# A change to a kernel

A Trainium2 kernel in raw Bass. Each change is traced through the code before it is run; then its result is given, and at the end why.

## The inputs

The reference program's inputs, by name, type and shape:

~~~text
L0_attn_x: float32 [1, 2048, 512]
L0_attn_Win: float32 [64, 512]
L0_attn_bin: float32 [64]
L0_attn_ln1_w: float32 [4, 64]
L0_attn_ln1_b: float32 [4, 64]
L0_attn_phz_re: float32 [4, 64]
L0_attn_phz_im: float32 [4, 64]
L0_attn_lc_re: float32 [4, 64]
L0_attn_lc_im: float32 [4, 64]
L0_attn_sc_lin: float32 [4, 64]
L0_attn_ln2_w: float32 [4, 64]
L0_attn_ln2_b: float32 [4, 64]
L0_attn_W1: float32 [4, 256, 64]
L0_attn_b1: float32 [4, 256]
L0_attn_W2: float32 [4, 64, 256]
L0_attn_b2: float32 [4, 64]
L0_attn_lnl_w: float32 [64]
L0_attn_lnl_b: float32 [64]
L0_attn_Wout: float32 [512, 64]
L0_attn_bout: float32 [512]
L0_ffn_codebook: float32 [8192, 8]
L0_ffn_idx_gate: int32 [1376, 64]
L0_ffn_idx_up: int32 [1376, 64]
L0_ffn_idx_down: int32 [512, 172]
~~~

## The kernel

This version passes the check below. Parts that the changes do not touch are left out, as marked.

~~~python
from contextlib import ExitStack
import numpy as np
import concourse.bass as bass
from concourse import mybir
F32 = mybir.dt.float32
F32R = mybir.dt.float32r
I32 = mybir.dt.int32
U16 = mybir.dt.uint16
ALU = mybir.AluOpType
ACT = mybir.ActivationFunctionType
P = 128
EPS = 1e-5
TINY = 1e-30
LN1_W, LN1_B, SC_LIN, LN2_W, LN2_B, B2, PHZ_RE, PHZ_IM, LC_RE, LC_IM, B1 = range(11)
PER_LAYER = 12
COS_C, SIN_C, DECAY, STATE0, B1P = 12, 13, 14, 15, 16
LAYER_COLS = 18
def build(nc, a, out):
    L, D = a["L0_attn_ln1_w"].shape
    T, V = a["L0_attn_x"].shape[1:]
    FF = a["L0_attn_W1"].shape[1]
    CB, CS = a["L0_ffn_codebook"].shape
    INNER = a["L0_ffn_idx_gate"].shape[0]
    C = 512
    NC = T // C
    NT = T // P
    TPC = C // P
    KT = V // P
    FK = FF // P
    FULL = INNER // P
    REST = INNER - FULL * P
    JG = V // CS
    JD = P // CS
    JH = JG // 2
    JP = JG + JH
    GROUPS = JP // JD
    QUADS = JP // 4
    TILES = FULL + 1
    PICKED = TILES - 1
    LOW = 512
    LT = LOW // P
    HIGH = CB // LOW
    SHARES = (6, 4)
    TURN_DOWN = (10, 5)
    FIRST_DOWN = 7
    AHEAD = 4
    NL = L * PER_LAYER
    LNL_W, LNL_B, BIN, ROWS = NL, NL + 1, NL + 2, NL + 3
# ... lines 49 to 52 left out
    parts = nc.dram_tensor("index_parts", (PICKED, 2, JP, P), U16).ap()
    with ctx:
        def sb(name, shape, dt=F32, where=ctx):
            return where.enter_context(nc.sbuf_tensor(name, shape, dt))
        def sem(name):
            return ctx.enter_context(nc.semaphore(name))
        bank = [ctx.enter_context(nc.psum_tensor(f"bank{i}", [P, 512], F32)) for i in range(8)]
# ... lines 60 to 65 left out
        idx_down = [sb(f"idx_down{b}", [P, KT, JD], I32) for b in range(2)]
        stage_more = sb("stage_more", [P, JP * CS])
        idx_more = sb("idx_more", [P, JP], I32)
        stats = sb("stats", [P, NT, 6])
# ... lines 70 to 72 left out
        eps = sb("eps", [P, 1])
        book = [sb(f"book{p}", [P, LT, CS * HIGH], F32R) for p in range(2)]
        adder = sb("adder", [P, 2 * P - CS], F32R)
        low_of = sb("low_of", [P, LT])
        high_of = sb("high_of", [P, 1])
        with attn_ctx:
            def at(name, shape, dt=F32):
                return sb(name, shape, dt, attn_ctx)
# ... lines 81 to 87 left out
            woutt = at("woutt", [D + 1, V])
            book_in = at("book_in", [P, HIGH, LT, CS])
            adder_in = at("adder_in", [P, 2 * P - CS])
            iota_low = at("iota_low", [P, LT], I32)
            iota_m = at("iota_m", [P, 1], I32)
            parts_t = at("parts_t", [JP, PICKED, 2, P], U16)
            rows = at("rows", [ROWS, P])
            cols = at("cols", [P, L, LAYER_COLS])
            last_cols = at("last_cols", [P, 3])
            lay = at("lay", [P, LAYER_COLS])
# ... lines 98 to 131 left out
        act_lo = sb("act_lo", [P, 2, T], F32R)
        one_hot = [sb(f"one_hot{b}", [P, LT, 4 * P], F32R) for b in range(2)]
        chosen = [sb(f"chosen{b}", [P, 2, 4 * P], F32R) for b in range(2)]
        bc = [sb(f"bc{b}", [P, 2, 4 * P], U16) for b in range(4)]
        sem_names = """gate_index_in0 gate_index_in1 down_index_in0 down_index_in1 gate_in0 gate_in1 down_in0 down_in1
            x_in0 x_in1 x_in2 x_in3 rows_in w_in bout_in consts_made masks_made turned_w turned_x x_kept h_made bout_made
            cols_made phase_sqrt phase_tanh q_made mag_made link b1_sum b1_made tables_made layer_cols w_copied
            centred squared averaged rooted normed silu_made rotated scanned damped mixed h_mid normed2
            spread ff_made ff_back last_normed attn_out x_added aggregated rstd_made shift_made x1_made x1_turned x1_hi x1_lo
            turned_stage w_hi w_lo gate_made up_made gate_silu product act_hi_made act_lo_made
            down_made down_added out_normed stored h_sum book_in idx_in idx_cleared idx_split parts_turned
            parts_kept parts_out bc_in0 bc_in1 bc_in2 bc_in3 one_hot_made candidates chosen_made more_in idx_more_in more_turned more_hi more_lo summed picked_kept iotas_made book_made w_kept eps_made means_made bout_sum
            stage_claimed spread_claimed rows_claimed lay_kept turn_begun turned_back stats_made""".split()
        s = {n: sem(n) for n in sem_names}
        ROW_DMAS = 10 + FK + 3
        block = ctx.enter_context(nc.Block())
        @block.sync
        def _(sp):
# ... lines 150 to 152 left out
            def gate_index(b, k, waited):
                if waited is not None:
                    sp.wait_ge(s[f"gate_in{b}"], waited * (16 * JH))
                    sp.sem_inc(s["rows_claimed"], 1)
                sp.dma_start(idx_gate[b][:, :], ig[bass.ds(k * P, P), JH:JG]).then_inc(s[f"gate_index_in{b}"], 16)
            def down_index(b, k, waited):
                if waited is not None:
                    sp.wait_ge(s[f"down_in{b}"], waited * (16 * KT * JD))
                    sp.sem_inc(s["rows_claimed"], 1)
                sp.dma_start(idx_down[b][:, :, :], idn[:, :, bass.ds(k * JD, JD)]).then_inc(s[f"down_index_in{b}"], 16)
            def spread_parts(n, slots):
                for slot in slots:
                    sp.wait_ge(s["chosen_made"], n * QUADS + slot - 3 + AHEAD)
                    sp.sem_inc(s["spread_claimed"], 1)
                    src = parts[bass.ds(n, 1), :, 4 * slot:4 * slot + 4, :].rearrange("o m j p -> o m (j p)").to_broadcast([P, 2, 4 * P])
                    sp.dma_start(bc[slot % 4][:, :, :], src).then_inc(s[f"bc_in{slot % 4}"], 16)
# ... lines 169 to 172 left out
            for n, name in enumerate(per_layer):
                sp.dma_start(rows[n:NL:PER_LAYER, :].rearrange("l (o d) -> l o d", o=2),
                             a[name].rearrange("l (o d) -> l o d", o=1).to_broadcast([L, 2, D])).then_inc(s["rows_in"], 16)
            for k in range(FK):
                sp.dma_start(rows[B1 + k:NL:PER_LAYER, :], a["L0_attn_b1"][:, k * P:(k + 1) * P]).then_inc(s["rows_in"], 16)
            for n, name in ((LNL_W, "L0_attn_lnl_w"), (LNL_B, "L0_attn_lnl_b"), (BIN, "L0_attn_bin")):
                sp.dma_start(rows[n:n + 1, :].rearrange("r (o d) -> r o d", o=2),
                             a[name].rearrange("(r o d) -> r o d", r=1, o=1).to_broadcast([1, 2, D])).then_inc(s["rows_in"], 16)
            sp.dma_start(picked_idx[:, 0:PICKED - 1, 0:JG], iu[P:last, :].rearrange("(k p) j -> p k j", p=P)).then_inc(s["idx_in"], 16)
            sp.dma_start(picked_idx[:, 0:PICKED - 1, JG:JP], ig[P:last, 0:JH].rearrange("(k p) j -> p k j", p=P)).then_inc(s["idx_in"], 16)
            for b in range(2):
                gate_index(b, b, None)
                down_index(b, b, None)
            sp.wait_ge(s["idx_cleared"], 1)
            sp.dma_start(picked_idx[0:REST, PICKED - 1, 0:JG], iu[last:INNER, :]).then_inc(s["idx_in"], 16)
            sp.dma_start(picked_idx[0:REST, PICKED - 1, JG:JP], ig[last:INNER, 0:JH]).then_inc(s["idx_in"], 16)
            for half in range(2):
                sp.dma_start(book_in[:, 8 * half:8 * half + 8, :, :],
                             a["L0_ffn_codebook"][half * CB // 2:(half + 1) * CB // 2, :].rearrange("(h k p) e -> p h k e", k=LT, p=P)
                             ).then_inc(s["book_in"], 16)
            for k in range(PICKED):
                sp.wait_ge(s["parts_kept"], k + 1)
                sp.dma_start(parts[k].rearrange("m j p -> j m p"), parts_t[:, k, :, :]).then_inc(s["parts_out"], 16)
            sp.wait_ge(s["parts_out"], 16 * PICKED)
            sp.wait_ge(s["x1_lo"], NT)
            with sp.Fori(0, FULL // 2 - 1) as i:
                for b in range(2):
                    turned = TURN_DOWN[b] + 5
                    spread_parts(2 * i + b, range(4))
                    gate_index(b, 2 * i + 2 + b, i + 1)
                    spread_parts(2 * i + b, range(4, turned))
                    down_index(b, 2 * i + 2 + b, i + 1)
                    spread_parts(2 * i + b, range(turned, QUADS))
            spread_parts(PICKED - 2, range(4))
            sp.wait_ge(s["gate_in0"], (FULL // 2) * (16 * JH))
            sp.dma_start(idx_gate[0][0:REST, :], ig[last:INNER, JH:JG]).then_inc(s["gate_index_in0"], 16)
            spread_parts(PICKED - 2, range(4, TURN_DOWN[0] + 5))
            sp.wait_ge(s["down_in0"], (FULL // 2) * (16 * KT * JD))
            sp.dma_start(idx_down[0][:, :, 0:REST // CS], idn[:, :, FULL * JD:]).then_inc(s["down_index_in0"], 16)
            spread_parts(PICKED - 2, range(TURN_DOWN[0] + 5, QUADS))
            spread_parts(PICKED - 1, range(QUADS))
            for t in range(NT):
                sp.wait_ge(s["out_normed"], t + 1)
                sp.dma_start(y_out[:, t, :], x[:, t, :]).then_inc(s["stored"], 16)
            sp.wait_ge(s["stored"], 16 * NT)
        @block.gpsimd
        def _(pool):
            pool.memset(ident[:, :], 0.0).then_inc(s["consts_made"], 1)
            pool.memset(perm[:, :], 0.0).then_inc(s["consts_made"], 1)
            pool.memset(dup_ident[:, :], 0.0).then_inc(s["consts_made"], 1)
            pool.wait_ge(s["consts_made"], 3)
            pool.affine_select(out=ident[:, :], in_=ident[:, :], compare_op=ALU.not_equal, fill=1.0, base=0,
                               pattern=[[-1, P]], channel_multiplier=1).then_inc(s["masks_made"], 1)
            for base, m in ((-D, perm), (D, perm), (0, dup_ident), (-D, dup_ident)):
                if base == D or (base == -D and m is dup_ident):
                    pool.wait_ge(s["masks_made"], 2 if m is perm else 4)
                pool.affine_select(out=m[:, :], in_=m[:, :], compare_op=ALU.not_equal, fill=1.0, base=base,
                                   pattern=[[-1, m.shape[1]]], channel_multiplier=1).then_inc(s["masks_made"], 1)
            pool.memset(adder_in[:, :], 0.0).then_inc(s["consts_made"], 1)
            pool.wait_ge(s["consts_made"], 4)
            block8 = adder_in[:, P - CS:P]
            pool.memset(block8, 1.0).then_inc(s["consts_made"], 1)
            pool.iota(iota_low[:, :], pattern=[[P, LT]], base=0, channel_multiplier=1).then_inc(s["iotas_made"], 1)
            pool.iota(iota_m[:, :], pattern=[[0, 1]], base=0, channel_multiplier=1).then_inc(s["iotas_made"], 1)
            pool.wait_ge(s["consts_made"], 5)
            pool.affine_select(out=block8, in_=block8, compare_op=ALU.is_ge, fill=0.0, base=0,
                               pattern=[[-HIGH, CS]], channel_multiplier=1).then_inc(s["masks_made"], 1)
            pool.wait_ge(s["masks_made"], 6)
            pool.affine_select(out=block8, in_=block8, compare_op=ALU.is_ge, fill=0.0, base=HIGH - 1,
                               pattern=[[HIGH, CS]], channel_multiplier=-1).then_inc(s["masks_made"], 1)
            def gather(dst, idx, sm):
                pool.indirect_dma_start(dst, None, a["L0_ffn_codebook"],
                                        bass.IndirectOffsetOnAxis(ap=idx, axis=0)).then_inc(sm, 16)
            def gather_gate(b, n):
                for j in range(JH):
                    gather(stage_gate[b][0:n, j * CS:(j + 1) * CS], idx_gate[b][0:n, j:j + 1], s[f"gate_in{b}"])
            def gather_down(b, jd):
                for q in range(KT):
                    for j in range(jd):
                        gather(stage_down[b][:, q, j * CS:(j + 1) * CS], idx_down[b][:, q, j:j + 1], s[f"down_in{b}"])
            def may_gather(index_in, arrived, turned):
                pool.wait_ge(s[index_in], arrived)
                pool.wait_ge(s["turned_stage"], turned)
                pool.sem_inc(s["stage_claimed"], 1)
            pool.wait_ge(s["idx_more_in"], 32)
            for j in range(JP):
                gather(stage_more[:, j * CS:(j + 1) * CS], idx_more[:, j:j + 1], s["more_in"])
            with pool.Fori(0, FULL // 2) as i:
                for b in range(2):
                    k = 2 * i + b
                    k = 2 * i + b
                    may_gather(f"gate_index_in{b}", i * 16 + 16, 2 * k - 3 + AHEAD)
                    gather_gate(b, P)
                    may_gather(f"down_index_in{b}", i * 16 + 16, 2 * k - 2 + AHEAD)
                    gather_down(b, JD)
            may_gather("gate_index_in0", (FULL // 2) * 16 + 16, 2 * FULL - 3 + AHEAD)
            gather_gate(0, REST)
            may_gather("down_index_in0", (FULL // 2) * 16 + 16, 2 * FULL - 2 + AHEAD)
            gather_down(0, REST // CS)
        @block.scalar
        def _(act):
            for c in range(NC):
                act.dma_start(x[:, c * TPC:(c + 1) * TPC, :], x_in[:, c * TPC:(c + 1) * TPC, :]).then_inc(s[f"x_in{c}"], 16)
            act.dma_start(win_in[:, :], a["L0_attn_Win"]).then_inc(s["w_in"], 16)
            act.dma_start(w1_in[:, :, :], a["L0_attn_W1"].rearrange("l (k p) d -> p (l k) d", p=P)).then_inc(s["w_in"], 16)
            act.dma_start(w2_in[:, :, :], a["L0_attn_W2"].rearrange("l d f -> d l f")).then_inc(s["w_in"], 16)
            act.dma_start(wout_in[:, :, :], a["L0_attn_Wout"].rearrange("(k p) d -> p k d", p=P)).then_inc(s["w_in"], 16)
            act.dma_start(bout_row[:, :], a["L0_attn_bout"].rearrange("(o v) -> o v", o=1)).then_inc(s["bout_in"], 16)
            def keep_x(t):
                act.wait_ge(s["turned_x"], t + 1)
                c = t // TPC
                if c >= 2:
                    act.wait_ge(s["h_sum"], c - 1)
                act.activation(xt[:, c % 2 * 2:c % 2 * 2 + 2, :, (t % TPC) * P:(t % TPC + 1) * P],
                               bank[4 + t % 4][:, :].rearrange("p (a b n) -> p a b n", a=2, b=2), ACT.Copy).then_inc(s["x_kept"], 1)
            def keep_h(c):
                act.wait_ge(s["h_sum"], c + 1)
                act.activation(h[:, c * C:(c + 1) * C], bank[c][0:D, :], ACT.Identity, bias=last_cols[0:D, 2:3]).then_inc(s["h_made"], 1)
            for t in range(TPC):
                keep_x(t)
            act.wait_ge(s["q_made"], 1)
            act.activation(small[:, 8, :], small[:, 7, :], ACT.Sqrt).then_inc(s["phase_sqrt"], 1)
            for t in range(TPC, 2 * TPC):
                keep_x(t)
            act.wait_ge(s["mag_made"], 1)
            act.activation(cols[:, :, DECAY], small[:, 9, :], ACT.Tanh).then_inc(s["phase_tanh"], 1)
            act.wait_ge(s["cols_made"], 1)
            keep_h(0)
            for c in range(2, NC):
                for t in range(c * TPC, (c + 1) * TPC):
                    keep_x(t)
                keep_h(c - 1)
            keep_h(NC - 1)
            for k in range(PICKED):
                act.wait_ge(s["parts_turned"], k + 1)
                act.activation(parts_t[:, k, :, :], bank[4 + k % 4][0:JP, 0:2 * P].rearrange("j (m p) -> j m p", m=2),
                               ACT.Copy).then_inc(s["parts_kept"], 1)
            def root(dst, src):
                return act.activation(dst, src, ACT.Abs_reciprocal_sqrt, bias=eps[0:dst.shape[0], :])
            act.wait_ge(s["eps_made"], 1)
            with act.Fori(0, L) as l:
                act.wait_ge(s["h_made"], l * NC + NC)
                act.wait_ge(s["w_kept"], 5)
                act.activation(w1t[:, :], w1t_all[:, bass.ds(l, 1), :].rearrange("d o f -> d (o f)"), ACT.Copy).then_inc(s["w_copied"], 1)
                act.activation(w2t[:, :, :].rearrange("p k d -> p (k d)"),
                               w2t_all[:, bass.ds(l, 1), :, :].rearrange("p o k d -> p (o k d)"), ACT.Copy).then_inc(s["w_copied"], 1)
                for c in range(NC):
                    act.wait_ge(s["centred"], l * 2 * NC + c + 1)
                    act.activation(sq[:, c, :], bank[c][:, :], ACT.Square).then_inc(s["squared"], 1)
                for c in range(NC):
                    act.wait_ge(s["averaged"], l * 2 * NC + c + 1)
                    root(rs[:, c, :], bank[4 + c][:, :]).then_inc(s["rooted"], 1)
                act.wait_ge(s["layer_cols"], l + 1)
                for c in range(NC):
                    act.wait_ge(s["normed"], l * NC + c + 1)
                    act.activation(sq[:, c, :], xn[:, c, :], ACT.Silu, bias=lay[:, LN1_B:LN1_B + 1],
                                   scale=lay[:, LN1_W:LN1_W + 1]).then_inc(s["silu_made"], 1)
                for c in range(NC):
                    act.wait_ge(s["centred"], l * 2 * NC + NC + c + 1)
                    act.activation(sq[0:D, c, :], bank[4 + c][0:D, :], ACT.Square).then_inc(s["squared"], 1)
                for c in range(NC):
                    act.wait_ge(s["averaged"], l * 2 * NC + NC + c + 1)
                    root(rs[0:D, c, :], bank[c][0:D, :]).then_inc(s["rooted"], 1)
                for c in range(NC):
                    act.wait_ge(s["spread"], l * NC + c + 1)
                    for k in range(FK):
                        last = act.activation(ff[:, c, k, :], bank[4 * k + c][:, :], ACT.Silu, bias=lay[:, B1P + k:B1P + k + 1])
                    last.then_inc(s["ff_made"], 1)
            for c in range(NC):
                act.wait_ge(s["centred"], L * 2 * NC + c + 1)
                act.activation(sq[0:D, c, :], bank[c][0:D, :], ACT.Square).then_inc(s["squared"], 1)
            for c in range(NC):
                act.wait_ge(s["averaged"], L * 2 * NC + c + 1)
                root(rs[0:D, c, :], bank[4 + c][0:D, :]).then_inc(s["rooted"], 1)
            def keep_x1(t):
                act.wait_ge(s["x1_turned"], t + 1)
                act.activation(x1t_hi[:, :, t * P:(t + 1) * P], bank[4 + t % 4][:, :].rearrange("p (k n) -> p k n", k=KT),
                               ACT.Copy).then_inc(s["x1_hi"], 1)
            def normalize(t, shifted, signal):
                act.wait_ge(s["shift_made"], shifted)
                act.activation(x[:, t, :], x[:, t, :], ACT.Identity, bias=shift[:, t:t + 1], scale=rstd[:, t:t + 1]).then_inc(s[signal], 1)
            for t in range(NT + 2):
                if t < NT:
                    act.wait_ge(s["aggregated"], t + 1)
                    root(rstd[:, t:t + 1], mv[:, t, 1:2]).then_inc(s["rstd_made"], 1)
                if 1 <= t <= NT:
                    normalize(t - 1, t, "x1_made")
                if t >= 2:
                    keep_x1(t - 2)
            def keep_picked(b, n, g):
                act.wait_ge(s["summed"], n * QUADS + 4 * g + 4 + AHEAD)
                w, q = (wu[b], g) if g < KT else (wg[b], g - KT)
                act.activation(w[:, :, q, :], bank[3][:, 0:2 * P].rearrange("p (m n) -> p m n", m=2), ACT.Copy).then_inc(s["picked_kept"], 1)
            def gate_hi(b, k, n):
                act.wait_ge(s["turned_stage"], 2 * k + 1 + AHEAD)
                act.activation(wg[b][:, 0, 2:KT, 0:n], bank[0][:, 0:2 * P].rearrange("p (k n) -> p k n", k=2)[:, :, 0:n],
                               ACT.Copy).then_inc(s["w_hi"], 1)
            def down_hi(b, k, n):
                act.wait_ge(s["turned_stage"], 2 * k + 2 + AHEAD)
                act.activation(wd[b][0:n, 0, :], bank[2][0:n, :], ACT.Copy).then_inc(s["w_hi"], 1)
            def silu(b, k, n, c):
                act.wait_ge(s["gate_made"], NC * k + c + 1)
                act.wait_ge(s["act_lo_made"], NC * k + c - 1 + AHEAD)
                act.activation(prod[0:n, c % 2, :], bank[0][0:n, :], ACT.Silu).then_inc(s["gate_silu"], 1)
            def product_hi(b, k, n, c):
                act.wait_ge(s["product"], NC * k + c + 1 + AHEAD)
                act.activation(act_hi[0:n, b, c * C:(c + 1) * C], prod[0:n, c % 2, :], ACT.Copy).then_inc(s["act_hi_made"], 1)
# ... lines 380 to 402 left out
            def out_roots(c):
                act.wait_ge(s["aggregated"], NT + (c + 1) * TPC)
                tiles = slice(c * TPC, (c + 1) * TPC)
                root(rstd[:, tiles], mv[:, tiles, 1:2].rearrange("p t o -> p (t o)")).then_inc(s["rstd_made"], 1)
# ... lines 407 to 420 left out
        def _(pe):
            def mm(dst, lhs, rhs, start=True, stop=True):
                return pe.matmul(dst, lhs, rhs, start=start, stop=stop)
            pe.sem_inc(s["turned_stage"], AHEAD)
            pe.wait_ge(s["masks_made"], 1)
            pe.wait_ge(s["rows_in"], 16 * ROW_DMAS)
            pe.transpose(bank[0][:, 0:ROWS], rows[:, :], ident[0:ROWS, 0:ROWS]).then_inc(s["turned_w"], 1)
            def turn_x(t):
                if t % TPC == 0:
                    pe.wait_ge(s[f"x_in{t // TPC}"], 16)
                if t >= 4:
                    pe.wait_ge(s["x_kept"], t - 3)
                for k in range(KT):
                    last = pe.transpose(bank[4 + t % 4][:, k * P:(k + 1) * P], x[:, t, k * P:(k + 1) * P], ident[:, :])
                last.then_inc(s["turned_x"], 1)
            def h_in(c):
                pe.wait_ge(s["x_kept"], (c + 1) * TPC)
                if c == 0:
                    pe.wait_ge(s["w_kept"], 5)
                    pe.wait_ge(s["b1_made"], 1)
                for k in range(KT):
                    last = mm(bank[c][0:D, :], wint[:, k, :], xt[:, c % 2 * 2 + k // 2, k % 2, :], k == 0, k == KT - 1)
                last.then_inc(s["h_sum"], 1)
# ... lines 444 to 465 left out
            for m in range(L * FK):
                last = mm(bank[0][:, m:m + 1], w1t_all[:, m // FK, (m % FK) * P:(m % FK + 1) * P], cols[0:D, m // FK, LN2_B:LN2_B + 1])
            last.then_inc(s["b1_sum"], 1)
            mm(bank[3][0:1, :], last_cols[0:D, 1:2], woutt[0:D, :]).then_inc(s["bout_sum"], 1)
# ... lines 470 to 525 left out
            def turn_x1(t):
                pe.wait_ge(s["x1_made"], t + 1)
                if t >= 4:
                    pe.wait_ge(s["x1_lo"], t - 3)
                for k in range(KT):
                    last = pe.transpose(bank[4 + t % 4][:, k * P:(k + 1) * P], x[:, t, k * P:(k + 1) * P], ident[:, :])
                last.then_inc(s["x1_turned"], 1)
# ... lines 533 to 540 left out
            def exact3(dst, w, v, start, stop):
                mm(dst, w[0], v[0], start, False)
                mm(dst, w[0], v[1], False, False)
                return mm(dst, w[1], v[0], False, stop)
            def candidates(n, slot):
                pe.wait_ge(s["one_hot_made"], n * QUADS + slot + 1)
                pe.wait_ge(s["chosen_made"], n * QUADS + slot - 1 + AHEAD)
                for m in range(2):
                    for q in range(LT):
                        last = mm(bank[4 + 2 * (slot % 2) + m][:, :], book[m][:, q, :], one_hot[slot % 2][:, q, :], q == 0, q == LT - 1)
                last.then_inc(s["candidates"], 1)
            def add_up(n, slot):
                pe.wait_ge(s["chosen_made"], n * QUADS + slot + 1 + AHEAD)
                if slot % 4 == 0:
                    pe.wait_ge(s["picked_kept"], n * GROUPS + slot // 4 + AHEAD)
                for jj in range(4):
                    j = slot % 4 * 4 + jj
                    last = mm(bank[3][:, 0:2 * P].rearrange("p (m n) -> p m n", m=2), adder[:, P - CS - CS * j:2 * P - CS - CS * j],
                              chosen[slot % 2][:, :, jj * P:(jj + 1) * P], j == 0, j == JD - 1)
                last.then_inc(s["summed"], 1)
            def turn_gate(b, i, k, n):
                pe.wait_ge(s["gate_silu"], NC * k + AHEAD)
                pe.wait_ge(s[f"gate_in{b}"], i * (16 * JH) + 16 * JH)
                for q in range(2):
                    last = pe.transpose(bank[0][:, q * P:q * P + n], stage_gate[b][0:n, q * P:(q + 1) * P], ident[0:n, 0:n])
                last.then_inc(s["turned_stage"], 1)
            def turn_down(b, i, n):
                if b == 0:
                    pe.wait_ge(s["down_added"], NT * i + AHEAD)
                pe.wait_ge(s[f"down_in{b}"], i * (16 * KT * JD) + 16 * KT * (n // CS))
                for q in range(KT):
                    last = pe.transpose(bank[2][0:n, q * P:(q + 1) * P], stage_down[b][:, q, 0:n], ident[:, :])
                last.then_inc(s["turned_stage"], 1)
# ... lines 574 to 641 left out
        def _(v):
            chained = [0]
            def link(ins):
                chained[0] += 1
                ins.then_inc(s["link"], 1)
                v.wait_ge(s["link"], chained[0])
            def tt(o, x0, x1, op):
                return v.tensor_tensor(o, x0, x1, op)
            v.sem_inc(s["act_lo_made"], AHEAD)
            v.sem_inc(s["product"], AHEAD)
            v.sem_inc(s["down_added"], AHEAD)
            v.memset(picked_idx[REST:P, PICKED - 1, :], 0).then_inc(s["idx_cleared"], 1)
            v.memset(eps[:, :], EPS).then_inc(s["eps_made"], 1)
            v.memset(mean_p[:, :], 1.0 / P).then_inc(s["means_made"], 1)
            v.memset(mean_d[:, :], 1.0 / D).then_inc(s["means_made"], 1)
            v.memset(hn[D:D + 1, :], 1.0)
            v.memset(sgn[0:D, :], 1.0)
            v.memset(sgn[D:P, :], -1.0)
            v.memset(tab[0:D, :, 0:1], 1.0)
            v.memset(tab[D:P, :, 0:1], 0.0)
            v.memset(tabq[0:D, :, 0:1], 0.0)
            link(v.memset(tabq[D:P, :, 0:1], 1.0))
            v.wait_ge(s["masks_made"], 5)
            v.tensor_scalar(centre[:, 0:D], ident[0:D, 0:D], -1.0 / D, None, ALU.add)
            v.tensor_scalar(centre[:, D:P], ident[0:D, 0:D], -1.0 / D, None, ALU.add).then_inc(s["means_made"], 1)
            v.wait_ge(s["turned_w"], 1)
            v.tensor_copy(cols[:, :, 0:PER_LAYER], bank[0][:, 0:NL].rearrange("p (l k) -> p l k", l=L))
            v.tensor_copy(last_cols[:, :], bank[0][:, NL:ROWS]).then_inc(s["cols_made"], 1)
            v.wait_ge(s["cols_made"], 1)
            re, im = cols[:, :, PHZ_RE], cols[:, :, PHZ_IM]
            S = [small[:, n, :] for n in range(12)]
            v.scalar_tensor_tensor(S[0], re, -1.0, re, ALU.mult, ALU.max)
            link(v.scalar_tensor_tensor(S[1], im, -1.0, im, ALU.mult, ALU.max))
            link(tt(S[2], S[0], S[1], ALU.max))
            v.tensor_scalar(S[0], S[2], TINY, None, ALU.max)
            v.tensor_scalar(S[3], S[2], TINY, None, ALU.is_ge)
            link(v.tensor_scalar(S[4], S[2], TINY, None, ALU.is_lt))
            link(v.reciprocal(S[1], S[0]))
            v.tensor_tensor(S[5], re, S[1], ALU.mult)
            link(v.tensor_tensor(S[6], im, S[1], ALU.mult))
            link(tt(S[0], S[5], S[3], ALU.mult))
            v.tensor_tensor(S[6], S[6], S[3], ALU.mult)
            link(tt(S[5], S[0], S[4], ALU.add))
            v.tensor_tensor(S[0], S[5], S[5], ALU.mult)
            link(tt(S[1], S[6], S[6], ALU.mult))
            tt(S[7], S[0], S[1], ALU.add).then_inc(s["q_made"], 1)
            v.wait_ge(s["idx_in"], 64)
            link(v.tensor_scalar(low_i, high_i, LOW - 1, None, ALU.bitwise_and))
            v.tensor_copy(low_f, low_i)
            link(v.tensor_scalar(high_i, high_i, LOW.bit_length() - 1, None, ALU.logical_shift_right))
            v.tensor_copy(high_f, high_i).then_inc(s["idx_split"], 1)
            v.wait_ge(s["turned_w"], 2)
            v.tensor_copy(w1t_all[:, 0:2, :].rearrange("d l f -> d (l f)"), bank[1][0:D, :]).then_inc(s["w_kept"], 1)
            v.wait_ge(s["turned_w"], 3)
            v.tensor_copy(w1t_all[:, 2:4, :].rearrange("d l f -> d (l f)"), bank[2][0:D, :]).then_inc(s["w_kept"], 1)
            v.wait_ge(s["turned_w"], 4)
            v.tensor_copy(w2t_all[:, :, :, :].rearrange("p l k d -> p (l k d)"), bank[3][:, :]).then_inc(s["w_kept"], 1)
            v.wait_ge(s["turned_w"], 5)
            v.tensor_copy(wint[:, :, :].rearrange("p k d -> p (k d)"), bank[1][:, 0:KT * D]).then_inc(s["w_kept"], 1)
            v.wait_ge(s["turned_w"], 6)
            v.tensor_copy(woutt[0:D, :], bank[2][0:D, :]).then_inc(s["w_kept"], 1)
            v.wait_ge(s["phase_sqrt"], 1)
            tt(S[9], S[2], S[8], ALU.mult).then_inc(s["mag_made"], 1)
            link(v.reciprocal(S[3], S[8]))
            def unit(k, x0, y0):
                tt(S[0], x0, x0, ALU.mult)
                link(tt(S[1], y0, y0, ALU.mult))
                link(tt(S[4], S[0], S[1], ALU.add))
                link(v.tensor_scalar(S[0], S[4], -0.5, 1.5, ALU.mult, ALU.add))
                tt(cosp[:, :, k], x0, S[0], ALU.mult)
                link(tt(sinp[:, :, k], y0, S[0], ALU.mult))
            tt(S[10], S[5], S[3], ALU.mult)
            link(tt(S[11], S[6], S[3], ALU.mult))
            unit(0, S[10], S[11])
            v.wait_ge(s["b1_sum"], 1)
            v.tensor_tensor(cols[:, :, B1P:B1P + FK], cols[:, :, B1:B1 + FK], bank[0][:, 0:L * FK].rearrange("p (l k) -> p l k", l=L),
                            ALU.add).then_inc(s["b1_made"], 1)
            v.wait_ge(s["bout_sum"], 1)
            v.wait_ge(s["bout_in"], 16)
            tt(woutt[D:D + 1, :], bank[3][0:1, :], bout_row[:, :], ALU.add).then_inc(s["bout_made"], 1)
            for k in range(9):
                w = 1 << k
                cw = cosp[:, :, k:k + 1].to_broadcast([P, L, w])
                sw = sinp[:, :, k:k + 1].to_broadcast([P, L, w])
                old, new = slice(0, w), slice(w, 2 * w)
                ta, tb = tmp[:, :, 0:w], tmp[:, :, C // 2:C // 2 + w]
                tt(ta, tab[:, :, old], cw, ALU.mult)
                link(tt(tb, tabq[:, :, old], sw, ALU.mult))
                link(tt(tab[:, :, new], ta, tb, ALU.subtract))
                if k < 8:
                    tt(ta, tab[:, :, old], sw, ALU.mult)
                    link(tt(tb, tabq[:, :, old], cw, ALU.mult))
                    tt(tabq[:, :, new], ta, tb, ALU.add)
                tt(S[0], cosp[:, :, k], cosp[:, :, k], ALU.mult)
                tt(S[1], sinp[:, :, k], sinp[:, :, k], ALU.mult)
                link(v.scalar_tensor_tensor(S[11], cosp[:, :, k], 2.0, sinp[:, :, k], ALU.mult, ALU.mult))
                link(tt(S[10], S[0], S[1], ALU.subtract))
                unit(k + 1, S[10], S[11])
            sg = sgn[:, 0:1].to_broadcast([P, L])
            v.tensor_copy(cols[:, :, COS_C], cosp[:, :, 9])
            tt(cols[:, :, SIN_C], sinp[:, :, 9], sg, ALU.mult)
            tt(S[0], cols[:, :, LC_RE], tab[:, :, 1], ALU.mult)
            link(tt(S[1], cols[:, :, LC_IM], tabq[:, :, 1], ALU.mult))
            link(tt(S[4], S[0], S[1], ALU.subtract))
            tt(cols[:, :, STATE0], S[4], sg, ALU.mult)
            v.wait_ge(s["iotas_made"], 2)
            v.wait_ge(s["masks_made"], 7)
            v.wait_ge(s["book_in"], 32)
            v.tensor_copy(low_of[:, :], iota_low[:, :])
            link(v.tensor_scalar(iota_m[:, :], iota_m[:, :], HIGH - 1, None, ALU.bitwise_and))
            v.tensor_copy(high_of[:, :], iota_m[:, :])
            v.tensor_copy(adder[:, :], adder_in[:, :])
            for q in range(LT):
                link(v.tensor_copy(book[0][:, q, :].rearrange("p (e h) -> p h e", e=CS), book_in[:, :, q, :]))
                tt(book[1][:, q, :].rearrange("p (e h) -> p h e", e=CS), book_in[:, :, q, :],
                   book[0][:, q, :].rearrange("p (e h) -> p h e", e=CS).bitcast(F32), ALU.subtract).then_inc(s["book_made"], 1)
            v.wait_ge(s["b1_made"], 1)
            v.wait_ge(s["phase_tanh"], 1)
            with v.Fori(0, L) as l:
                v.wait_ge(s["h_made"], l * NC + NC)
                v.tensor_copy(tab_l[:, :], tab[:, bass.ds(l, 1), :].rearrange("p o c -> p (o c)"))
                v.tensor_copy(lay[:, :], cols[:, bass.ds(l, 1), :].rearrange("p o c -> p (o c)")).then_inc(s["lay_kept"], 1)
                v.wait_ge(s["lay_kept"], l + 1)
                v.tensor_scalar(turn_a[:, :], perm[:, :], lay[:, SIN_C:SIN_C + 1], None, ALU.mult).then_inc(s["turn_begun"], 1)
                v.tensor_scalar(scale_add[:, :], dup_ident[:, :], lay[:, SC_LIN:SC_LIN + 1], None, ALU.mult)
                v.wait_ge(s["turn_begun"], l + 1)
                v.scalar_tensor_tensor(turn[:, :], ident[:, :], lay[:, COS_C:COS_C + 1], turn_a[:, :], ALU.mult, ALU.add
                                       ).then_inc(s["layer_cols"], 1)
                for c in range(NC):
                    v.wait_ge(s["rooted"], l * 2 * NC + c + 1)
                    tt(xn[:, c, :], bank[c][:, :], rs[:, c, :], ALU.mult).then_inc(s["normed"], 1)
                for c in range(NC):
                    v.wait_ge(s["silu_made"], l * NC + c + 1)
                    tt(xn[:, c, :], sq[:, c, :], tab_l[:, :], ALU.mult).then_inc(s["turned_back"], 1)
                    v.wait_ge(s["turned_back"], l * NC + c + 1)
                    if c:
                        v.wait_ge(s["rotated"], l * (NC - 1) + c)
                    state = bank[4 + c - 1][:, 0:1] if c else lay[:, STATE0:STATE0 + 1]
                    v.tensor_tensor_scan(g[:, c, :], lay[:, DECAY:DECAY + 1].to_broadcast([P, C]), xn[:, c, :], state,
                                         ALU.mult, ALU.add).then_inc(s["scanned"], 1)
                    v.wait_ge(s["scanned"], l * NC + c + 1)
                    tt(xn[:, c, :], g[:, c, :], tab_l[:, :], ALU.mult).then_inc(s["damped"], 1)
                for c in range(NC):
                    v.wait_ge(s["mixed"], l * NC + c + 1)
                    hc = h[:, c * C:(c + 1) * C]
                    tt(hc, hc, bank[c][0:D, :], ALU.add).then_inc(s["h_mid"], 1)
                for c in range(NC):
                    v.wait_ge(s["rooted"], l * 2 * NC + NC + c + 1)
                    v.scalar_tensor_tensor(g[0:D, c, :], bank[4 + c][0:D, :], lay[0:D, LN2_W:LN2_W + 1], rs[0:D, c, :],
                                           ALU.mult, ALU.mult).then_inc(s["normed2"], 1)
                for c in range(NC):
                    v.wait_ge(s["ff_back"], l * NC + c + 1)
                    hc = h[:, c * C:(c + 1) * C]
                    v.scalar_tensor_tensor(hc, bank[c][0:D, :], lay[0:D, B2:B2 + 1], hc, ALU.add, ALU.add).then_inc(s["h_made"], 1)
            for c in range(NC):
                v.wait_ge(s["rooted"], L * 2 * NC + c + 1)
                v.scalar_tensor_tensor(hn[0:D, c * C:(c + 1) * C], bank[c][0:D, :], last_cols[0:D, 0:1], rs[0:D, c, :],
                                       ALU.mult, ALU.mult).then_inc(s["last_normed"], 1)
            def measure(t, n):
                v.bn_stats(stats[:, t, :], x[:, t, :]).then_inc(s["stats_made"], 1)
                v.wait_ge(s["stats_made"], n + 1)
                v.bn_aggr(mv[:, t, :], stats[:, t, :]).then_inc(s["aggregated"], 1)
            def make_shift(first, n, roots):
                v.wait_ge(s["rstd_made"], roots)
                tiles = slice(first, first + n)
                v.scalar_tensor_tensor(shift[:, tiles], mv[:, tiles, 0:1].rearrange("p t o -> p (t o)"), -1.0, rstd[:, tiles],
                                       ALU.mult, ALU.mult).then_inc(s["shift_made"], 1)
            def keep_lo(t):
                v.wait_ge(s["x1_hi"], t + 1)
                tt(x1t_lo[:, :, t * P:(t + 1) * P], bank[4 + t % 4][:, :].rearrange("p (k n) -> p k n", k=KT),
                   x1t_hi[:, :, t * P:(t + 1) * P].bitcast(F32), ALU.subtract).then_inc(s["x1_lo"], 1)
            for t in range(NT + 4):
                if t < NT:
                    v.wait_ge(s["attn_out"], t + 1)
                    tt(x[:, t, :], x[:, t, :], bank[t % 4][:, :], ALU.add).then_inc(s["x_added"], 1)
                    v.wait_ge(s["x_added"], t + 1)
                    measure(t, t)
                if 1 <= t <= NT:
                    make_shift(t - 1, 1, t)
                if t >= 4:
                    keep_lo(t - 4)
            def one_hots(n, slot):
                v.wait_ge(s[f"bc_in{slot % 4}"], n * (16 * QUADS // 4) + 16 * (slot // 4) + 16)
                v.wait_ge(s["candidates"], n * QUADS + slot - 1 + AHEAD)
                for q in range(LT):
                    last = v.tensor_scalar(one_hot[slot % 2][:, q, :], bc[slot % 4][:, 0, :], low_of[:, q:q + 1], None,
                                           ALU.is_equal)
                last.then_inc(s["one_hot_made"], 1)
            def choose(n, slot):
                v.wait_ge(s["candidates"], n * QUADS + slot + 1 + AHEAD)
                v.wait_ge(s["summed"], n * QUADS + slot - 1 + AHEAD)
                for m in range(2):
                    last = v.scalar_tensor_tensor(chosen[slot % 2][:, m, :], bc[slot % 4][:, 1, :], high_of[:, 0:1],
                                                  bank[4 + 2 * (slot % 2) + m][:, :], ALU.is_equal, ALU.mult)
                last.then_inc(s["chosen_made"], 1)
            def gate_lo(b, k, n):
                v.wait_ge(s["w_hi"], 2 * k + 1)
                tt(wg[b][:, 1, 2:KT, 0:n], bank[0][:, 0:2 * P].rearrange("p (k n) -> p k n", k=2)[:, :, 0:n],
                   wg[b][:, 0, 2:KT, 0:n].bitcast(F32), ALU.subtract).then_inc(s["w_lo"], 1)
            def down_lo(b, k, n):
                v.wait_ge(s["w_hi"], 2 * k + 2)
                tt(wd[b][0:n, 1, :], bank[2][0:n, :], wd[b][0:n, 0, :].bitcast(F32), ALU.subtract).then_inc(s["w_lo"], 1)
            def product(b, k, n, c):
                v.wait_ge(s["up_made"], NC * k + c + 1)
                v.wait_ge(s["gate_silu"], NC * k + c + 1 + AHEAD)
                pc = prod[0:n, c % 2, :]
                tt(pc, pc, bank[1][0:n, :], ALU.mult).then_inc(s["product"], 1)
            def product_lo(b, k, n, c):
                v.wait_ge(s["act_hi_made"], NC * k + c + 1)
                tok = slice(c * C, (c + 1) * C)
                tt(act_lo[0:n, b, tok], prod[0:n, c % 2, :], act_hi[0:n, b, tok].bitcast(F32), ALU.subtract).then_inc(s["act_lo_made"], 1)
            def add_down(i, t, banks):
                v.wait_ge(s["down_made"], NT * i + t + 1)
                tt(x[:, t, :], x[:, t, :], bank[banks[t % len(banks)]][:, :], ALU.add).then_inc(s["down_added"], 1)
            v.sem_inc(s["chosen_made"], AHEAD)
            v.wait_ge(s["more_hi"], 1)
            tt(wu[0][:, 1, :, :], bank[1][:, :].rearrange("p (k n) -> p k n", k=KT), wu[0][:, 0, :, :].bitcast(F32), ALU.subtract
               ).then_inc(s["more_lo"], 1)
            v.wait_ge(s["more_hi"], 2)
            tt(wg[0][:, 1, 0:2, :], bank[3][:, 0:2 * P].rearrange("p (k n) -> p k n", k=2), wg[0][:, 0, 0:2, :].bitcast(F32), ALU.subtract
               ).then_inc(s["more_lo"], 1)
            with v.Fori(0, FULL // 2) as i:
                for b in range(2):
                    k = 2 * i + b
                    for slot in range(QUADS):
                        if slot == 0:
                            one_hots(k, 0)
                            if b and NC * SHARES[0] == QUADS:
                                product(0, 2 * i, P, NC - 1)
                                product_lo(0, 2 * i, P, NC - 1)
                        if slot < QUADS - 1:
                            one_hots(k, slot + 1)
                        if slot == 0:
                            gate_lo(b, k, P)
                        if slot == TURN_DOWN[b] + 1:
                            down_lo(b, k, P)
                        if b and 0 <= slot - 1 - FIRST_DOWN < NT:
                            add_down(i, slot - 1 - FIRST_DOWN, (2,))
                        choose(k, slot)
                        c, share = divmod(slot, SHARES[b])
                        if 1 <= c <= NC and share == 1:
                            product(b, k, P, c - 1)
                        if 1 <= c <= NC and share == 2:
                            product_lo(b, k, P, c - 1)
            gate_lo(0, FULL, REST)
            for c in range(NC + 1):
                if c < NC:
                    product(0, FULL, REST, c)
                    product_lo(0, FULL, REST, c)
                if c == 0:
                    down_lo(0, FULL, REST)
                else:
                    for t in range((c - 1) * TPC, c * TPC):
                        add_down(FULL // 2, t, (2, 4, 5, 6))
                        v.wait_ge(s["down_added"], NT * (FULL // 2) + t + 1 + AHEAD)
# ... lines 897 to 900 left out
_INS = ["L0_attn_x", "L0_attn_Win", "L0_attn_bin", "L0_attn_ln1_w", "L0_attn_ln1_b", "L0_attn_phz_re", "L0_attn_phz_im",
# ... lines 902 to 904 left out
def kernel(**inputs):
# ... lines 906 to 909 left out
    for name in _INS:
        array = np.ascontiguousarray(inputs[name])
        arrays[f"in_{name}"] = array
        args[name] = nc.dram_tensor(f"in_{name}", array.shape, mybir.dt.from_np(array.dtype), kind="ExternalInput").ap()
    shape = inputs["L0_attn_x"].shape
    out = nc.dram_tensor("out_x", shape, F32, kind="ExternalOutput").ap()
# ... lines 916 to 919 left out
~~~

## The check

Each version is built for the chip and then run in the instruction-level simulator with its race detector on. The run must end, and the outputs must be finite and agree with the reference within bounds. A version can fail by a data race, a semaphore race, a deadlock, NaN or inf, wrong values, a read of memory that it has not written, or a refusal by the build. The simulator fills memory that was never written with NaN and refuses most reads of bytes that still belong to an earlier tile. The race detector takes semaphore waits and drains, with what follows from them, as order. Queue order serves between TensorE's matmuls and transposes, except in the row-tile case below; on another engine it does not order a compute instruction's write after an earlier compute instruction's read, whatever the distance. It also counts as data races, when nothing orders them, two engines on one PSUM bank and 32-partition quadrant, reads included; two matmuls from different row tiles of one tiling mode into one bank and quadrant; and two Pool instructions in which different Q7 cores both read or both write the same 16 partitions, the cores being counted from each operand's start partition. A wait on an engine's compute instruction covers its earlier compute instructions. Most reads of SBUF or PSUM bytes last written under another tensor's name are refused, padding included.

## Change 1, to the kernel above

~~~diff
--- before.py
+++ after.py
@@ -272,6 +272,8 @@
         @block.scalar
         def _(act):
             for c in range(NC):
+                if c == 1:
+                    act.wait_ge(s["rows_in"], 16 * ROW_DMAS)
                 act.dma_start(x[:, c * TPC:(c + 1) * TPC, :], x_in[:, c * TPC:(c + 1) * TPC, :]).then_inc(s[f"x_in{c}"], 16)
             act.dma_start(win_in[:, :], a["L0_attn_Win"]).then_inc(s["w_in"], 16)
             act.dma_start(w1_in[:, :, :], a["L0_attn_W1"].rearrange("l (k p) d -> p (l k) d", p=P)).then_inc(s["w_in"], 16)
@@ -744,17 +746,6 @@
             link(tt(S[1], cols[:, :, LC_IM], tabq[:, :, 1], ALU.mult))
             link(tt(S[4], S[0], S[1], ALU.subtract))
             tt(cols[:, :, STATE0], S[4], sg, ALU.mult)
-            v.wait_ge(s["iotas_made"], 2)
-            v.wait_ge(s["masks_made"], 7)
-            v.wait_ge(s["book_in"], 32)
-            v.tensor_copy(low_of[:, :], iota_low[:, :])
-            link(v.tensor_scalar(iota_m[:, :], iota_m[:, :], HIGH - 1, None, ALU.bitwise_and))
-            v.tensor_copy(high_of[:, :], iota_m[:, :])
-            v.tensor_copy(adder[:, :], adder_in[:, :])
-            for q in range(LT):
-                link(v.tensor_copy(book[0][:, q, :].rearrange("p (e h) -> p h e", e=CS), book_in[:, :, q, :]))
-                tt(book[1][:, q, :].rearrange("p (e h) -> p h e", e=CS), book_in[:, :, q, :],
-                   book[0][:, q, :].rearrange("p (e h) -> p h e", e=CS).bitcast(F32), ALU.subtract).then_inc(s["book_made"], 1)
             v.wait_ge(s["b1_made"], 1)
             v.wait_ge(s["phase_tanh"], 1)
             with v.Fori(0, L) as l:
@@ -793,6 +784,17 @@
                     v.wait_ge(s["ff_back"], l * NC + c + 1)
                     hc = h[:, c * C:(c + 1) * C]
                     v.scalar_tensor_tensor(hc, bank[c][0:D, :], lay[0:D, B2:B2 + 1], hc, ALU.add, ALU.add).then_inc(s["h_made"], 1)
+            v.wait_ge(s["iotas_made"], 2)
+            v.wait_ge(s["masks_made"], 7)
+            v.wait_ge(s["book_in"], 32)
+            v.tensor_copy(low_of[:, :], iota_low[:, :])
+            link(v.tensor_scalar(iota_m[:, :], iota_m[:, :], HIGH - 1, None, ALU.bitwise_and))
+            v.tensor_copy(high_of[:, :], iota_m[:, :])
+            v.tensor_copy(adder[:, :], adder_in[:, :])
+            for q in range(LT):
+                link(v.tensor_copy(book[0][:, q, :].rearrange("p (e h) -> p h e", e=CS), book_in[:, :, q, :]))
+                tt(book[1][:, q, :].rearrange("p (e h) -> p h e", e=CS), book_in[:, :, q, :],
+                   book[0][:, q, :].rearrange("p (e h) -> p h e", e=CS).bitcast(F32), ALU.subtract).then_inc(s["book_made"], 1)
             for c in range(NC):
                 v.wait_ge(s["rooted"], L * 2 * NC + c + 1)
                 v.scalar_tensor_tensor(hn[0:D, c * C:(c + 1) * C], bank[c][0:D, :], last_cols[0:D, 0:1], rs[0:D, c, :],
~~~

### Trace

1. Hunks in order.
 - Hunk 1: ScalarE waits for `rows_in` at `16 * ROW_DMAS` before it issues the `x` load with c = 1.
 - Hunk 2: removes from VectorE, before the layer loop, the waits on `iotas_made`, `masks_made` and `book_in`, the writes of `low_of`, `iota_m`, `high_of`, `adder` and `book`, and five `link` calls (one plus LT = 4).
 - Hunk 3: puts the same block after `v.Fori(0, L)`, before the `hn` writes. Shapes and PSUM banks do not change.

2. Can the new ScalarE wait starve? `rows_in` is raised only by the SP row loads in the printed lines. PE waits for the same total, 16 * (10 + FK + 3), before its first transpose. The printed SP row loads come before SP's waits on `idx_cleared` and `parts_kept`. Lines 150-152 and 169-172 are left out; nothing printed makes SP's row loads depend on ScalarE. ScalarE has issued only the load `x_in0` by then, and the later loads follow once the rows have landed. PE's `turn_x(4)` waits for `x_in1`, which merely comes later. No cycle is visible.

3. Does the wait make a semaphore ambiguous? It asks for the full sum of all row loads, so no partial completion can stand in for another's. `x_in1` to `x_in3` keep one increment of 16 each. Settled.

4. Are the `link` counts still right? `chained[0]` rises in the order of emission. The layer loop has no `link` call; it uses `lay_kept`, `turn_begun`, `turned_back` and `scanned`. The moved calls therefore take the same numbers as before, and each wait follows its own increment.

5. Are the moved block's sources ready and still intact? `iota_low`, `iota_m` and `adder_in` come from Pool under `iotas_made` 2 and `masks_made` 7; `book_in` comes from two SP loads, total 32. All four waits' producers run without VectorE's loop. The sources live in `attn_ctx`, whose space goes to later tensors such as `act_hi`. ScalarE's `act_hi` writes wait for `product`, a VectorE increment after the moved block, so they stay behind the reads of `book_in`.

6. Are the moved outputs ready for their readers? PE's `candidates` needs `one_hot_made`, raised after the block. `one_hots` reads `low_of` after `bc_in`, which SP starts after `x1_lo`; that covers all earlier VectorE work. `choose` reads `high_of` later still. No wait on `book_made` is printed; if PE has one in unprinted lines, its position is not judged.

7. What else did the removed waits cover? `masks_made` 5, waited earlier, already covers `ident`, both `perm` selects and both `dup_ident` selects. The `link` waits need more care. Just before the removed block stand:
 `link(tt(S[4], S[0], S[1], ALU.subtract))`
 `tt(cols[:, :, STATE0], S[4], sg, ALU.mult)`
The second carries no increment. Before the change, the first removed `link`, on the `iota_m` mask, waited for a later VectorE instruction and so covered this write.

8. What stands between that write and its first reader now? Next come waits on `b1_made` 1 and `phase_tanh` 1, then at l = 0 `h_made` NC = 4, then `tensor_copy(tab_l, ...)`, then `v.tensor_copy(lay[:, :], cols[:, bass.ds(l, 1), :]...)`. The copy reads all 18 columns, column 15 (`STATE0`) included.
 - `b1_made` was raised by a VectorE add well before the nine table steps.
 - `phase_tanh` follows `mag_made`, also earlier.
 - `h_made` 4 follows `h_sum`, itself behind `x_kept`, `w_kept` 5 and `b1_made`. None descends from the `STATE0` write.
`COS_C` (12) and `SIN_C` (13) are safe, because the `S[1]` and `S[4]` links come after them. Only column 15 is left bare.

9. Might VectorE's own pipeline order it? The Trainium skill's VectorE page says the flush between instructions does not make a same-engine read-after-write safe. The `tab_l` copy lies between them, and that page measured one intervening instruction removing the stale read on the chip; but for a VectorE read after a VectorE write the check counts only semaphore waits and drains as order, and none here covers the write. The other dependent VectorE reads around here, such as `unit`, are linked. At l = 0 the copy of `cols` and the `STATE0` write touch the same bytes with no order. The wait on `lay_kept` comes after the copy and covers only readers of `lay`.

10. Weighing: hunk 1 holds, and the moved sources and outputs keep their order in the printed lines. The lost `link` leaves a VectorE read-after-write on `cols[:, :, STATE0]` at the first trip, met on every schedule before the moved block runs. The forecast is a data race report; any unseen `book_made` placement would rank behind it or is unknown.

Verdict before the run: it fails with a data race (chance of passing: 8 in 100).

### Result

The version failed with a data race.

~~~text
RaceCondition: Single-core race (core 0)
READ(cols) without proper synchronization with prior op WRITE(cols) which is DVE instruction #198, but this READ is only synchronized with DVE instructions through #197.
Prior Instruction I-4758 : DVE TensorTensor wait:S[link]>=99 out=[dt.float32@cols_set+15:[[72, 128], [18, 4]]] in=[dt.float32@small_set+16:[[48, 128], [1, 4]], dt.float32@sgn_set:[[1, 128], [0, 4]]] op=AluOpType.mult 
Current Instruction I-4778 : DVE TensorCopy out=[dt.float32@lay_set:[[18, 128], [1, 18]]] in=[dt.float32@cols_set:R[DVE_tmp_4783][[72, 128], [1, 18]]]  update:S[lay_kept]++1
~~~

## Trying a fix

Steps 7 and 8 found this fault. DVE instruction #198, I-4758, is the uncounted `STATE0` write at `cols_set+15`; its `link` >= 99 is the preceding wait. The `lay` copy, I-4778, is ordered only through #197. A repair must supply a completion wait or an explicit drain between them; linking the write itself does so at the source.

~~~diff
--- before.py
+++ after.py
@@ -746,5 +746,5 @@
             link(tt(S[1], cols[:, :, LC_IM], tabq[:, :, 1], ALU.mult))
             link(tt(S[4], S[0], S[1], ALU.subtract))
-            tt(cols[:, :, STATE0], S[4], sg, ALU.mult)
+            link(tt(cols[:, :, STATE0], S[4], sg, ALU.mult))
             v.wait_ge(s["b1_made"], 1)
             v.wait_ge(s["phase_tanh"], 1)
~~~

The `link` makes VectorE wait for the `STATE0` write, and so for the `COS_C` and `SIN_C` writes before it, ahead of the first copy into `lay`. `chained[0]` numbers the later moved calls one higher, with the matching increments, and no other printed engine waits on `link`. The write's own producers are already complete, so no cycle arises. The main risk is a left-out wait on `book_made` before PE's layer work, which could deadlock; a pass is likely. Chance of passing: 86 in 100.

The patched version passed the check.

The run confirms that the moved block, the new `rows_in` wait and the patched link pass together; neither part was tested alone, and the patched version was not run on a chip. The patch cures the fault by a real completion wait. It gives up only the overlap of that write with what VectorE issues next. The forecast's deadlock risk over `book_made` was a guess at left-out lines.

## Why change 1 failed

The check takes only waits and drains as order for a VectorE read after a VectorE write. In the kernel before the change, the `link` on the `iota_m` mask, issued after the `STATE0` write, covered it. On a chip the VectorE page measured one intervening DVE instruction removing such a stale read, and the `tab_l` copy stands between. Harm is therefore unlikely, though this pair was not run on a chip.

The trace in hindsight. Steps 7 and 8 decided it and hold. One false count: step 5 says "All four waits' producers", but the moved block has three such waits, on `iotas_made`, `masks_made` and `book_in`; nothing rests on it. Step 9 says that the wait on `lay_kept` covers only readers of `lay`; it also covers VectorE's earlier instructions, such as the `tab_l` copy, for what follows the wait. It still comes too late for the copy of `cols`. Step 5 on the reuse of space by `act_hi`, and steps 2 and 6, leaned in part on left-out lines. The pass of the patched version, which keeps the moved block and the new `rows_in` wait, settles the doubts of steps 2 to 6 for the simulator.

To carry over. When a block with completion waits is moved away, list each earlier write or read that only those waits covered, and find which remaining order covers it before the next access that conflicts with it, including a wide copy that reads one written column among many.
